# Rotated adaptive convolution, then focused linear attention with a depthwise term

A Trainium2 kernel in raw Bass, and a series of changes to it. Each change is traced through the code, then its result is given.

For each of B images the kernel normalises X, convolves it with a rotated kernel held in BD, normalises again, and runs focused linear attention with a depthwise term and an output projection. All five engines run their own streams over units of 512 pixels: with C = 256 and a 64 by 64 image, NU = 8, NT = 32 and PAIRS = 16. PE multiplies into eight PSUM tensors, ACT and DVE evacuate and do the elementwise work, gpsimd forms low halves and residuals, and SP moves data. Buffers are reused in halves p or h, and counting semaphores order each reuse. Several semaphores get starting credits, so that a wait for count n + 1 stands for the use two steps earlier.

## The inputs

The reference program's inputs, by name, type and shape:

~~~text
x: float32 [16, 256, 64, 64]
L0_conv_base_kernel: float32 [8, 32, 32, 3, 3]
L0_conv_ap_w1: float32 [64, 256]
L0_conv_ap_b1: float32 [64]
L0_conv_ap_w2: float32 [8, 64]
L0_conv_ap_b2: float32 [8]
L0_conv_meta_w1: float32 [64, 256]
L0_conv_meta_b1: float32 [64]
L0_conv_meta_w2: float32 [256, 64]
L0_conv_meta_b2: float32 [256]
L1_conv_Wq: float32 [256, 256]
L1_conv_bq: float32 [256]
L1_conv_Wkv: float32 [512, 256]
L1_conv_bkv: float32 [512]
L1_conv_Wproj: float32 [256, 256]
L1_conv_bproj: float32 [256]
L1_conv_dwc_w: float32 [32, 1, 5, 5]
L1_conv_dwc_b: float32 [32]
L1_conv_scale_param: float32 [1, 1, 256]
~~~

## The kernel

This version passes the check below. Parts that the changes do not touch are left out, as marked.

~~~python
import concourse.bass as bass
from concourse import mybir
from contextlib import ExitStack
def conv_then_focused_attention(
    nc: bass.Bass,
    x: bass.AP,
    conv_w: bass.AP,
    mlp_w1: bass.AP,
    mlp_b1: bass.AP,
    mlp_w2: bass.AP,
    mlp_b2: bass.AP,
    wqkv: bass.AP,
    bqkv: bass.AP,
    head_scale: bass.AP,
    wproj: bass.AP,
    bproj: bass.AP,
    dw_rows: bass.AP,
    dw_taps: bass.AP,
    dw_b: bass.AP,
    out: bass.AP,
):
    f32, f16, bf16 = mybir.dt.float32, mybir.dt.float16, mybir.dt.bfloat16
    ALU = mybir.AluOpType
    ACT = mybir.ActivationFunctionType
    AX = mybir.AxisListType
    RMAX = bass.bass_isa.ReduceOp.max
    B, C, N = x.shape
    P = 128
    HALVES = C // P
    IMG = 64
    UNIT = 512
    NU = N // UNIT
    TPU = UNIT // P
    NT = N // P
    HD = 32
    HEADS = C // HD
    HPH = HEADS // HALVES
    TAPS = 9
    STRIP = 16
    NS = IMG // STRIP
    SROWS, SCOLS = STRIP + 2, IMG + 2
    PROWS = SROWS // 2
    NPARTS = 2 * HALVES * NS
    CHUNKS = 2 * HALVES * NS
    PAIRS = 2 * NU
    XS = 64.0
    GN_EPS = 1e-5
    FOCUS_EPS = 1e-6
    TINY = 1e-30
    KVC = P + HPH
    QUARTER_PI = 0.7853981633974483
    HALF_PI = 1.5707963267948966
    ctx = ExitStack()
    with ctx:
        def sb(name, shape, dt=f32):
            return ctx.enter_context(nc.sbuf_tensor(name, shape, dt))
        def pb(name):
            return ctx.enter_context(nc.psum_tensor(name, [P, 512], f32))
        def sem(name):
            return ctx.enter_context(nc.semaphore(name))
        X = sb("X", [P, HALVES, N])
        XHL = sb("XHL", [P, 2, HALVES, N], f16)
        V = sb("V", [P, HD, 2, NT * HEADS], f16)
        FM = V[:, :, :, :].rearrange("p c a n -> p (c a n)").bitcast(f32).rearrange("p (c n) -> p c n", c=HD)
        TP = sb("TP", [P, HD, 3, 2, P], f16)
        WQ = sb("WQ", [P, 2, HALVES, 3 * C], f16)
        BQ = sb("BQ", [P, 3 * C], f16)
        ONES = sb("ONES", [P, P], f16)
        WP = sb("WP", [P, 2, HALVES, C], f16)
        FL = sb("FL", [P, C])
        BD = sb("BD", [P, 2, HALVES, TAPS, P], f16)
        ZEROS = BD[0:32, 0, 0, 0:2, 32:32 + P // 2 + 1]
        KB = sb("KB", [P, HALVES, TAPS, HD])
        W1 = sb("W1", [P, HALVES, P])
        W2 = sb("W2", [P, C])
        GM = sb("GM", [P, P])
        ID = sb("ID", [P, P])
        KVS = sb("KVS", [P, HALVES, KVC])
        COEF = sb("COEF", [P, TAPS, HALVES * TAPS])
        WK = sb("WK", [P, 3 * 1024])
# ... lines 81 to 83 left out
        SN = 2 * 2 * SROWS * SCOLS // 2
        S = WK[:, 0:SN].bitcast(f16).rearrange("p (g a r c) -> p g a r c", g=2, a=2, r=SROWS)
        VT = sb("VT", [P, 2, 2, HALVES, P + 2])
        QT = VT[:, :, :, :, :].rearrange("p a b c d -> p (a b c d)")[:, 0:1024].rearrange(
            "p (a h n) -> p a h n", a=2, h=HALVES)
        XN = sb("XN", [P, 2, PROWS * IMG])
        ROT = XN[:, 0, :].rearrange("p (h t o) -> p h t o", h=HALVES, t=TAPS)
        RTMP = XN[:, 1, :].rearrange("p (h t o) -> p h t o", h=HALVES, t=TAPS)
        O = sb("O", [P, 2, 2 * C])
        OT = sb("OT", [P, 2, HALVES, UNIT], f16)
        Y = sb("Y", [P, HALVES, UNIT])
        TR = sb("TR", [P, UNIT])
        B1 = sb("B1", [P, 1])
        B2 = sb("B2", [P, 2, HALVES])
        BP = sb("BP", [P, HALVES])
        DWB = sb("DWB", [P, HD])
        CK = sb("CK", [P, 2])
        XX = sb("XX", [P, 2, TAPS])
        ST = sb("ST", [P, HALVES, NU, 6])
        MV = sb("MV", [P, HALVES, 2])
        GS = sb("GS", [P, 8, HALVES])
        MEAN, DEV, SPREAD, VAR, ROOT, STD, RSTD, POOLED = (GS[:, i, :] for i in range(8))
        PR = sb("PR", [P, 9, HALVES])
        SC0, BI0, SC1, BI1, MODA, STDN, CBN, STDC, CBC = (PR[:, i, :] for i in range(9))
        HID = sb("HID", [P, 3])
        ZB = sb("ZB", [P, 4, HALVES])
        SIN = sb("SIN", [P, 3, HALVES])
        TT = sb("TT", [P, 2, HALVES, TAPS])
        TW = sb("TW", [P, 3, 2, HALVES * TAPS])
        S2 = sb("S2", [P, TPU])
        S6 = sb("S6", [P, TPU])
        RATIO = sb("RATIO", [P, 2, TPU])
        NORM = sb("NORM", [P, TPU])
        Z = sb("Z", [P, 2, HEADS])
        SCAL = sb("SCAL", [P, 24])
        def col(i):
            return SCAL[:, i:i + 1]
# ... lines 121 to 123 left out
        F = [pb("F0"), pb("F1")]
        VA = [pb("VA0"), pb("VA1")]
        T = [pb("T0"), pb("T1")]
        PP = pb("PP")
        SM = pb("SM")
        w_in = sem("w_in")
        taps_in = sem("taps_in")
        x_in = sem("x_in")
        y_out = [sem("y_out0"), sem("y_out1")]
        set_dve = sem("set_dve")
        set_act = sem("set_act")
# ... lines 135 to 155 left out
        conv_full, x1_rdy = sem("conv_full"), sem("x1_rdy")
        f_full, f_max, f_sq = sem("f_full"), sem("f_max"), sem("f_sq")
        f_cube, f_six, f_ratio, f_root = sem("f_cube"), sem("f_six"), sem("f_ratio"), sem("f_root")
        k_scaled, cube_used = sem("k_scaled"), sem("cube_used")
        v_full, v_hi, v_true, v_lo = sem("v_full"), sem("v_hi"), sem("v_true"), sem("v_lo")
        ones_rdy = sem("ones_rdy")
        state_full, state_rdy = sem("state_full"), sem("state_rdy")
        dw_full, fm_rdy = sem("dw_full"), sem("fm_rdy")
        qt_rdy, attn_full, o_rdy = sem("qt_rdy"), sem("attn_full"), sem("o_rdy")
        ot_full, oh_rdy, ol_rdy = sem("ot_full"), sem("oh_rdy"), sem("ol_rdy")
        y_full, y_act, y_rdy = sem("y_full"), sem("y_act"), sem("y_rdy")
        tr_rdy, kept = sem("tr_rdy"), sem("kept")
        L_CR, X1_CR, MAX_CR, CUBE_CR, USED_CR, SIX_CR = 2, 2, 2, 2, 2, 4
        VLO_CR, FM_CR, O_CR, OL_CR, YA_CR = 2, 2, 2, 2, 1
        N_W = 12
        N_CHAIN = 59
        block = ctx.enter_context(nc.Block())
        VF = V[:, :, :, :].rearrange("p c a n -> p (c a n)").bitcast(f32)
        wq32 = VF[:, 0:1536].rearrange("p (h n) -> p h n", h=HALVES)
        bq32 = VF[:, 1536:2304]
        sc32 = VF[:, 2304:2560]
        wp32 = VF[:, 2560:3072].rearrange("p (h n) -> p h n", h=HALVES)
        dt32 = VF[:, 3072:3872]
        W_A, W_B, W_C, W_D, W_E, W_F = (VF[:, 4096 + 256 * i:4352 + 256 * i] for i in range(6))
        bh16 = VF[:, 6144:6528].bitcast(f16)
        bl16 = VF[:, 6528:6912].bitcast(f16)
        dsum = VF[:, 6912:6944]
        CH2 = HD // 2
        TS = XHL[:, :, :, :].rearrange("p a h n -> p (a h n)").bitcast(f32)[:, 0:CH2 * 3 * P].rearrange(
            "p (c k n) -> p c k n", c=CH2, k=3)
        REVS = CH2 * 3 * P // 512
        REV = XN[:, 1, 0:P]
        TPM = TP[:, :, :, :, :].rearrange("p c k a n -> p (c k) a n")
        def strip_rows(s, p):
            lo, hi = PROWS * p, PROWS * (p + 1)
            if s == 0 and p == 0:
                lo = 1
            if s == NS - 1 and p == 1:
                hi -= 1
            return lo, hi, STRIP * s - 1 + lo
        def carry(eng):
            eng.sem_inc(carried, 1)
        @block.sync
        def _(sp):
            sp.dma_start(wq32, wqkv.rearrange("(h p) n -> p h n", p=P)).then_inc(w_in, 16)
            sp.dma_start(bq32, bqkv[0, :].partition_broadcast(P)).then_inc(w_in, 16)
            sp.dma_start(sc32, head_scale[0, :].partition_broadcast(P)).then_inc(w_in, 16)
            sp.dma_start(wp32, wproj.rearrange("(h p) n -> p h n", p=P)).then_inc(w_in, 16)
            sp.dma_start(dt32, dw_taps[0, :].partition_broadcast(P)).then_inc(w_in, 16)
            sp.dma_start(DWB[:, :], dw_b[0, :].partition_broadcast(P)).then_inc(w_in, 16)
            sp.dma_start(KB[:, :, :, :], conv_w.rearrange("(h p) t o -> p h t o", p=P)).then_inc(w_in, 16)
            sp.dma_start(W1[:, :, :], mlp_w1.rearrange("(h p) n -> p h n", p=P)).then_inc(w_in, 16)
            sp.dma_start(W2[:, :], mlp_w2).then_inc(w_in, 16)
            sp.dma_start(B1[:, :], mlp_b1).then_inc(w_in, 16)
            sp.dma_start(B2[:, :, :].rearrange("p k h -> p (k h)"), mlp_b2).then_inc(w_in, 16)
            sp.dma_start(BP[:, :], bproj).then_inc(w_in, 16)
            xv = x.rearrange("b (h p) n -> b p h n", p=P)
            ov = out.rearrange("b (h p) n -> b p h n", p=P)
            def load(c, u):
                sp.dma_start(X[:, :, bass.ds(u * UNIT, UNIT)],
                             xv[bass.ds(c, 1), :, :, bass.ds(u * UNIT, UNIT)].rearrange("b p h n -> p (b h) n")
                             ).then_inc(x_in, 16)
            def store(b, u):
                for h in range(HALVES):
                    sp.wait_ge(y_rdy, (b * NU + u) * HALVES + h + 1)
                    sp.dma_start(ov[bass.ds(b, 1), :, h, bass.ds(u * UNIT, UNIT)].rearrange("b p n -> p (b n)"),
                                 Y[:, h, :]).then_inc(y_out[h], 16)
            def load_next(c, u):
                sp.wait_ge(xn_rdy, (c - 1) * 2 * NPARTS + NPARTS + HALVES * (u + 1))
                load(c, u)
            with sp.Fori(0, NU) as u:
                load(0, u)
            for rnd in range(2):
                if rnd == 1:
                    sp.wait_ge(rev_full, REVS)
                for rin in range(2):
                    for rout in range(2):
                        for k in range(3):
                            dy = 2 * (k - 1) + rin - rout + 3
                            src = bass.AP(dw_rows.tensor, (rnd * CH2 * 7 + dy) * P,
                                          [[1, IMG], [7 * P, CH2], [1, IMG]])
                            sp.dma_start(TS[IMG * rin:IMG * (rin + 1), :, k, IMG * rout:IMG * (rout + 1)],
                                         src).then_inc(taps_in, 16)
            with sp.Fori(0, NU) as u:
                load_next(1, u)
            with sp.Fori(0, B - 2) as b:
                with sp.Fori(0, NU) as u:
                    store(b, u)
                    load_next(b + 2, u)
            for b in (B - 2, B - 1):
                with sp.Fori(0, NU) as u:
                    store(b, u)
            for h in range(HALVES):
                sp.wait_ge(y_out[h], 16 * B * NU)
        @block.gpsimd
        def _(pool):
            g = nc.gpsimd
            g.memset(ID[:, :], 0.0).then_inc(set_pool, 1)
            g.memset(GM[:, :], 1.0 / 8).then_inc(set_pool, 1)
            pool.wait_ge(set_pool, 2)
            g.affine_select(out=ID[:, :], in_=ID[:, :], compare_op=ALU.not_equal, fill=1.0, base=0,
                            pattern=[[-1, P]], channel_multiplier=1).then_inc(set_pool, 1)
            gv = GM[:, :].rearrange("p (g e) -> p g e", e=8)
            g.affine_select(out=gv, in_=gv, compare_op=ALU.is_ge, fill=0.0, base=0,
                            pattern=[[-8, P // 8], [0, 8]], channel_multiplier=1).then_inc(set_pool, 1)
            pool.wait_ge(set_pool, 4)
            g.affine_select(out=gv, in_=gv, compare_op=ALU.is_ge, fill=0.0, base=7,
                            pattern=[[8, P // 8], [0, 8]], channel_multiplier=-1).then_inc(set_pool, 1)
            g.memset(REV, 0.0).then_inc(set_pool, 1)
            for k in (IMG - 1, 3 * IMG - 1):
                pool.wait_ge(set_pool, 6 + k // IMG // 2)
                g.affine_select(out=REV, in_=REV, compare_op=ALU.not_equal, fill=1.0, base=-k,
                                pattern=[[1, P]], channel_multiplier=1).then_inc(set_pool, 1)
            pool.wait_ge(set_dve, 1)
            g.partition_all_reduce(SCAL[:, 0:4], S6[:, 0:4], P, RMAX).then_inc(set_pool, 1)
            pool.sem_inc(l_rdy, L_CR)
            pool.wait_ge(ready, 1)
            def low(n, dst, hi, src):
                pool.wait_ge(xn_rdy, n + 1)
                pool.wait_ge(h_rdy, n + 1)
                carry(pool)
                g.tensor_tensor(dst, src, hi, ALU.subtract).then_inc(l_rdy, 1)
            def conv_inputs(c, first):
                if not first:
                    pool.wait_ge(cube_used, (c - 1) * 2 * PAIRS + PAIRS + USED_CR)
                    carry(pool)
                for h in range(HALVES):
                    for s in range(NS):
                        i = h * NS + s
                        gi = c * HALVES * NS + i
                        if not first or i >= 2:
                            pool.wait_ge(conv_full, 2 * gi - 2)
                            carry(pool)
                        buf = S[:, i % 2, :, :, :]
                        for e in (0, SCOLS - 1):
# ... lines 291 to 294 left out
                        else:
                            pool.sem_inc(border, 1)
                        for p in range(2):
                            lo, hi, _ = strip_rows(s, p)
                            low(c * 2 * NPARTS + 2 * i + p, buf[:, 1, lo:hi, 1:SCOLS - 1],
                                buf[:, 0, lo:hi, 1:SCOLS - 1],
                                XN[:, p, 0:(hi - lo) * IMG].rearrange("p (r c) -> p r c", c=IMG))
            def attn_inputs(c, u, first):
                for h in range(HALVES):
                    if not first:
                        pool.wait_ge(tr_rdy, ((c - 1) * NU + u + 1) * HALVES)
                        pool.wait_ge(f_full, (c - 1) * 2 * PAIRS + PAIRS + 2 * (u + 1))
                    low(c * 2 * NPARTS + NPARTS + HALVES * u + h, XHL[:, 1, h, bass.ds(u * UNIT, UNIT)],
                        XHL[:, 0, h, bass.ds(u * UNIT, UNIT)], XN[:, h, 0:UNIT])
            def residual(b, u):
                for h in range(HALVES):
                    pool.wait_ge(y_rdy, (b * NU + u) * HALVES + h)
                    carry(pool)
                    g.tensor_tensor(TR[:, :], XHL[:, 0, h, bass.ds(u * UNIT, UNIT)],
                                    XHL[:, 1, h, bass.ds(u * UNIT, UNIT)], ALU.add).then_inc(tr_rdy, 1)
            def batch(b, last):
                pool.wait_ge(attn_full, b * NT)
                carry(pool)
                g.memset(VT[:, :, :, :, P:P + 1], 1.0).then_inc(ones_rdy, 1)
                if not last:
                    conv_inputs(b + 1, False)
                    with pool.Fori(0, NU) as u:
                        residual(b, u)
                        attn_inputs(b + 1, u, False)
                else:
                    with pool.Fori(0, NU) as u:
                        residual(b, u)
            conv_inputs(0, True)
            with pool.Fori(0, NU) as u:
                attn_inputs(0, u, True)
            with pool.Fori(0, B - 1) as b:
                batch(b, False)
            batch(B - 1, True)
        @block.vector
        def _(dve):
            v = nc.vector
            steps = [0, 0]
            def setup(ins):
                steps[0] += 1
                ins.then_inc(chain, 1)
                dve.wait_ge(chain, steps[0])
            for t in (ONES, BQ, KVS, BD, HID):
                setup(v.memset(t[:], XS if t is ONES else 0.0))
            setup(v.memset(CK[:, :], HALF_PI))
            for t in range(TAPS):
                setup(v.memset(XX[:, 0, t:t + 1], float(t % 3 - 1)))
                setup(v.memset(XX[:, 1, t:t + 1], float(t // 3 - 1)))
            for s, n in ((x1_rdy, X1_CR), (f_max, MAX_CR), (f_cube, CUBE_CR), (v_lo, VLO_CR), (o_rdy, O_CR),
                         (ol_rdy, OL_CR), (cube_used, USED_CR)):
                dve.sem_inc(s, n)
            dve.wait_ge(w_in, 16 * N_W)
            setup(v.tensor_scalar(W_A, sc32, -1.0, None, ALU.mult))
            setup(v.tensor_tensor(W_A, W_A, sc32, ALU.min))
            dve.sem_inc(soft_rdy, 1)
            dve.wait_ge(set_act, 1)
            v.tensor_scalar(W_D, W_C, 1.0, None, ALU.add).then_inc(soft_rdy, 1)
            dve.wait_ge(soft_rdy, 2)
            setup(v.tensor_scalar(W_B, W_D, -1.0, None, ALU.add))
            setup(v.tensor_scalar(W_F, W_B, 0.0, None, ALU.is_equal))
            setup(v.tensor_tensor(W_B, W_B, W_F, ALU.add))
            setup(v.reciprocal(W_B, W_B))
            setup(v.tensor_tensor(W_B, W_B, W_C, ALU.mult))
            dve.wait_ge(set_act, 2)
# ... lines 363 to 385 left out
            setup(v.tensor_reduce(s_t, dsum, AX.X, ALU.max))
            dve.sem_inc(set_dve, 1)
            dve.wait_ge(set_pool, 9)
            def over(dst, src, top):
                setup(v.tensor_scalar(dst, src, TINY, None, ALU.max))
                setup(v.reciprocal(dst, dst))
                if top != 1.0:
                    setup(v.tensor_scalar(dst, dst, top, None, ALU.mult))
# ... lines 394 to 418 left out
            for src, hi, lo, a in ((wq32, WQ[:, 0], WQ[:, 1], a_w), (wp32, WP[:, 0], WP[:, 1], a_p),
# ... lines 420 to 422 left out
                setup(v.tensor_tensor(lo, src, hi, ALU.subtract))
            setup(v.tensor_copy(BQ[0:1, :], bh16[0:1, :]))
            setup(v.tensor_copy(BQ[32:33, :], bl16[32:33, :]))
            dve.sem_inc(ready, 1)
            for i in range(2 * REVS):
                dve.wait_ge(tp_act, i + 1)
# ... lines 429 to 432 left out
            def link(c, ins):
                steps[1] += 1
                ins.then_inc(chain, 1)
                dve.wait_ge(chain, c * N_CHAIN + base + steps[1])
# ... lines 437 to 463 left out
            def rotation(c):
                v.tensor_tensor(POOLED, DEV, RSTD, ALU.mult).then_inc(pooled_rdy, 1)
                dve.wait_ge(hid_mm, c + 1)
                link(c, v.tensor_tensor(HID[:, 2:3], SM[:, 4:5], B1[:, :], ALU.add))
                for k in range(2):
                    r = slice(64 * k, 64 * k + 64)
                    v.tensor_scalar(HID[r, k:k + 1], HID[r, 2:3], 0.0, None, ALU.max).then_inc(hid_rdy, 1)
                dve.wait_ge(z_mm, c + 1)
                v.tensor_tensor(ZB[:, 0:2, :], SM[:, 8:12].rearrange("p (h k) -> p k h", k=2), B2[:, :, :],
# ... lines 473 to 492 left out
                for j in range(TAPS):
# ... lines 494 to 497 left out
                    if j:
                        link(c, v.tensor_tensor(ROT, ROT, RTMP, ALU.add))
                dve.sem_inc(rot_rdy, 1)
                dve.wait_ge(bd_hi, 4 * (c + 1))
                for q in range(4):
                    r = slice(32 * q, 32 * q + 32)
                    v.tensor_tensor(BD[r, 1, :, :, r], ROT[r], BD[r, 0, :, :, r], ALU.subtract).then_inc(bd_lo, 1)
            def x_stats(c, u):
                for h in range(HALVES):
                    v.bn_stats(ST[:, h, bass.ds(u, 1), :].rearrange("p u s -> p (u s)"),
                               X[:, h, bass.ds(u * UNIT, UNIT)]).then_inc(stats_rdy, 1)
            def conv_steps(c, first):
                if not first:
                    dve.wait_ge(cube_used, (c - 1) * 2 * PAIRS + PAIRS + USED_CR)
                def high(i):
                    s = i % NS
# ... lines 514 to 545 left out
            def floor_max(n, p):
                dve.wait_ge(f_full, n + 1)
                fl = FL[:, :].unsqueeze(1).broadcast_to([P, 2, C])
                v.tensor_tensor(K0[:, p, :].rearrange("p (t n) -> p t n", t=2),
                                F[p][:, :].rearrange("p (t n) -> p t n", t=2), fl, ALU.max).then_inc(f_max, 1)
            def cube(n, p):
                dve.wait_ge(f_sq, 2 * (n + 1))
                dve.wait_ge(cube_used, n + 1)
                dve.wait_ge(f_six, 2 * n + 2)
                v.tensor_tensor(K3[:, p, :], K2[:, p, :], K0[:, p, :], ALU.mult).then_inc(f_cube, 1)
            def ratio(g, a, b):
                dve.wait_ge(f_six, 4 * (g + 1) + SIX_CR)
                v.reciprocal(RATIO[:, 1, :], b[:, :]).then_inc(f_ratio, 1)
                dve.wait_ge(f_ratio, 2 * g + 1)
                v.tensor_tensor(RATIO[:, 0, :], a[:, :], RATIO[:, 1, :], ALU.mult).then_inc(f_ratio, 1)
# ... lines 561 to 570 left out
                    for t in range(2):
                        dst = bass.ds((u * TPU + 2 * p + t) * HEADS, HEADS)
                        last = v.scalar_tensor_tensor(
                            V[:, :, 1, dst], VA[p][:, t * C:(t + 1) * C].rearrange("p (c h) -> p c h", c=HD), v_fac,
                            V[:, :, 0, dst], ALU.mult, ALU.subtract)
                    last.then_inc(v_lo, 1)
                ratio(b * 2 * NU + u, S2, S6)
                dve.wait_ge(f_root, b * 2 * NU + u + 1)
                for p in range(2):
                    for t in range(2):
                        ks = K3[:, p, t * C:(t + 1) * C]
                        last = v.tensor_scalar(ks, ks, NORM[:, 2 * p + t:2 * p + t + 1], None, ALU.mult)
                        last.then_inc(k_scaled, 1)
            def keep(b):
                dve.wait_ge(y_rdy, b * NU * HALVES)
                v.tensor_copy(PR[:, 7:9, :], PR[:, 5:7, :]).then_inc(kept, 1)
            def state(b):
                dve.wait_ge(state_full, b + 1)
                for h in range(HALVES):
                    o_v, o_d = (HPH, 0) if h == 0 else (0, P)
                    for q in range(HPH):
                        r = slice(32 * q, 32 * q + 32)
                        v.tensor_copy(KVS[r, h, o_v + q:o_v + P:HPH], T[h][r, q:P:HPH]).then_inc(state_rdy, 1)
                        v.tensor_copy(KVS[r, h, o_d + q:o_d + q + 1], T[h][r, P:P + 1]).then_inc(state_rdy, 1)
            def attend(b, u, t):
                i = b * NT + u * TPU + t
                p, a = t // 2, VA[t % 2]
                dve.wait_ge(attn_full, i + 1)
                if t == 0:
                    dve.wait_ge(f_root, b * 2 * NU + NU + u + 1)
                zt = Z[:, t % 2, :]
                zh = zt.rearrange("p (h f) -> p h f", h=HALVES)
                av = a[:, :]
                den = bass.AP(av.tensor, av.offset, [list(av.ap[0]), [KVC + P, HALVES], [1, HPH]])
                v.tensor_scalar(zh, den, NORM[:, t:t + 1], None, ALU.add).then_inc(z_rdy, 1)
                dve.wait_ge(z_rdy, 3 * i + 1)
                v.reciprocal(zt, zt).then_inc(z_rdy, 1)
                dve.wait_ge(z_rdy, 3 * i + 2)
                o = O[:, p, (t % 2) * C:(t % 2 + 1) * C]
                v.tensor_tensor(o.rearrange("p (c h f) -> p h c f", c=HD, h=HALVES),
                                a[:, HPH:HPH + C].rearrange("p (h c f) -> p h c f", h=HALVES, c=HD),
                                zh.unsqueeze(2).broadcast_to([P, HALVES, HD, HPH]), ALU.mult).then_inc(z_rdy, 1)
                dve.wait_ge(z_rdy, 3 * i + 3)
                oc = o.rearrange("p (c e) -> p c e", c=HD)
                v.tensor_tensor(oc, oc, FM[:, :, bass.ds((u * TPU + t) * HEADS, HEADS)], ALU.add).then_inc(o_rdy, 1)
            def finish(b, u, h):
                e = (b * NU + u) * HALVES + h
                dve.wait_ge(y_act, e + 1 + YA_CR)
                dve.wait_ge(tr_rdy, e + 1)
                v.scalar_tensor_tensor(Y[:, h, :], TR[:, :], STDC[:, h:h + 1], Y[:, h, :], ALU.mult,
                                       ALU.add).then_inc(y_rdy, 1)
            def low_out(b, u, p):
                m = b * PAIRS + 2 * u + p
                dve.wait_ge(oh_rdy, m + 1)
                hi, lo = (OT[:, i, :, 2 * P * p:2 * P * (p + 1)] for i in range(2))
                v.scalar_tensor_tensor(lo, T[p][:, :].rearrange("p (h n) -> p h n", h=HALVES), a_o, hi, ALU.mult,
                                       ALU.subtract).then_inc(ol_rdy, 1)
            def phase_q(b, u, q, att, fin, nxt):
                n0 = b * 2 * PAIRS + PAIRS + 2 * u
# ... lines 630 to 648 left out
            def batch(b, last):
                keep(b)
                with dve.Fori(0, NU // 2) as u:
                    phase_kv(b, u)
                if not last:
                    dve.wait_ge(x_in, 16 * NU * (b + 2))
                    carry(dve)
                with dve.Fori(NU // 2, NU) as u:
                    phase_kv(b, u)
                    if not last:
                        x_stats(b + 1, 2 * (u - NU // 2))
                        x_stats(b + 1, 2 * (u - NU // 2) + 1)
                state(b)
                if not last:
                    dve.wait_ge(l_rdy, (b + 1) * 2 * NPARTS + L_CR)
                    steps[1] = 0
                    statistics(b + 1, 0)
                    rotation(b + 1)
                    conv_steps(b + 1, False)
                for u in range(2):
                    if u == 1:
                        dve.wait_ge(fm_rdy, HD * (b + 1) + FM_CR)
                    phase_q(b, u, True, u > 0, False, False)
                    if u == 0 and not last:
                        statistics(b + 1, 1)
                        assert steps[1] == N_CHAIN, steps
                with dve.Fori(2, NU) as u:
                    phase_q(b, u, True, True, True, not last)
                phase_q(b, NU, False, True, True, not last)
                phase_q(b, NU + 1, False, False, True, not last)
# ... lines 679 to 693 left out
        def _(act):
# ... lines 695 to 699 left out
            act.wait_ge(ready, 1)
            for s, n in ((f_six, SIX_CR), (fm_rdy, FM_CR), (y_act, YA_CR)):
                act.sem_inc(s, n)
            for i in range(2 * REVS):
                act.wait_ge(rev_full, i + 1)
                a.activation(TPM[:, 4 * i:4 * i + 4, 0, :], F[i % 2][:, :].rearrange("p (m n) -> p m n", m=4),
                             ACT.Copy, scale=a_t).then_inc(tp_act, 1)
            def root(n):
                act.wait_ge(var_rdy, n + 1)
                a.activation(ROOT, VAR, ACT.Sqrt).then_inc(root_rdy, 1)
# ... lines 710 to 717 left out
            def kernels(c):
                act.wait_ge(rot_rdy, c + 1)
                for q in range(4):
                    r = slice(32 * q, 32 * q + 32)
                    a.copy(BD[r, 0, :, :, r], ROT[r]).then_inc(bd_hi, 1)
            def conv_inputs(c):
                act.wait_ge(norm_rdy, 2 * c + 1)
# ... lines 725 to 729 left out
                            lo, hi, row = strip_rows(s, p)
                            act.wait_ge(l_rdy, n + 1)
                            a.activation(XN[:, p, 0:(hi - lo) * IMG],
                                         X[:, h, row * IMG:(row + hi - lo) * IMG], ACT.Identity,
                                         scale=SC0[:, h:h + 1], bias=BI0[:, h:h + 1]).then_inc(xn_rdy, 1)
            def attn_inputs(c, u):
                for h in range(HALVES):
                    n = c * 2 * NPARTS + NPARTS + HALVES * u + h
                    act.wait_ge(l_rdy, n + 1)
                    a.activation(XN[:, h, 0:UNIT], X[:, h, bass.ds(u * UNIT, UNIT)], ACT.Identity,
                                 scale=SC1[:, h:h + 1], bias=BI1[:, h:h + 1]).then_inc(xn_rdy, 1)
            def squares(n, p):
                act.wait_ge(f_max, n + 1 + MAX_CR)
                act.wait_ge(f_cube, n + 1)
                act.wait_ge(f_six, 2 * n + 2)
                for t in range(2):
                    ts = slice(t * C, (t + 1) * C)
                    a.activation(K2[:, p, ts], K0[:, p, ts], ACT.Square, scale=inv_a,
                                 accum_out=S2[:, 2 * p + t:2 * p + t + 1]).then_inc(f_sq, 1)
            def sixths(n, p):
                act.wait_ge(f_cube, n + 1 + CUBE_CR)
                for t in range(2):
                    a.activation(K2[:, p, t * C:(t + 1) * C], K3[:, p, t * C:(t + 1) * C], ACT.Square, scale=inv_a,
                                 accum_out=S6[:, 2 * p + t:2 * p + t + 1]).then_inc(f_six, 1)
            def norms(g, factor):
                act.wait_ge(f_ratio, 2 * (g + 1))
                a.activation(NORM[:, :], RATIO[:, 0, :], ACT.Sqrt, scale=factor).then_inc(f_root, 1)
            def phase_kv(b, u):
                n0 = b * 2 * PAIRS + 2 * u
# ... lines 759 to 767 left out
                for p in range(2):
                    act.wait_ge(cube_used, n0 + p + 1)
                    for t in range(2):
                        last = a.activation(
# ... lines 772 to 776 left out
                    sixths(n0 + p, p)
                norms(b * 2 * NU + u, inv_a2)
            def depthwise(b, c):
                n = b * HD + c
                for q in range(2):
                    act.wait_ge(dw_full, n + q + 1)
                    a.activation(FM[:, bass.ds(c + q, 1), :].rearrange("p c n -> p (c n)"), F[q][:, 0:NT * HEADS],
                                 ACT.Identity, scale=fm_fac, bias=DWB[:, bass.ds(c + q, 1)]).then_inc(fm_rdy, 1)
            def transposed_q(b, u, p):
                act.wait_ge(cube_used, b * 2 * PAIRS + PAIRS + 2 * u + p + 1 + USED_CR)
                a.copy(QT[:, p, :, :], T[p][:, :].rearrange("p (h n) -> p h n", h=HALVES)).then_inc(qt_rdy, 1)
            def output(b, u, h):
                e = (b * NU + u) * HALVES + h
                act.wait_ge(y_full, e + 1)
                act.wait_ge(y_out[h], 16 * (b * NU + u))
                a.activation(Y[:, h, :], PP[:, :], ACT.Identity, scale=out_fac, bias=CBC[:, h:h + 1]
                             ).then_inc(y_act, 1)
            def high_out(b, u, p):
                act.wait_ge(ot_full, b * PAIRS + 2 * u + p + 1)
                a.activation(OT[:, 0, :, 2 * P * p:2 * P * (p + 1)],
                             T[p][:, :].rearrange("p (h n) -> p h n", h=HALVES), ACT.Copy, scale=a_o
                             ).then_inc(oh_rdy, 1)
            def phase_q(b, u, q, att, fin, nxt):
                n0 = b * 2 * PAIRS + PAIRS + 2 * u
                for p in range(2):
                    if att:
                        transposed_q(b, u - 1, p)
                    if q:
                        squares(n0 + p, p)
# ... lines 806 to 816 left out
            def batch(b, last):
                with act.Fori(0, NU) as u:
                    phase_kv(b, u)
                for g in range(4):
                    with act.Fori(0, HD // 8) as i:
                        depthwise(b, g * (HD // 4) + 2 * i)
                    if not last and g == 1:
                        root(2 * (b + 1))
                    if not last and g == 3:
                        squash(b + 1)
                if not last:
                    kernels(b + 1)
                    conv_inputs(b + 1)
                act.wait_ge(kept, b + 1)
                for u in range(2):
                    phase_q(b, u, True, u > 0, False, False)
                    if u == 0 and not last:
                        root(2 * (b + 1) + 1)
                if not last:
                    act.wait_ge(norm_rdy, 2 * (b + 1) + 2)
                with act.Fori(2, NU) as u:
                    phase_q(b, u, True, True, True, not last)
                phase_q(b, NU, False, True, True, not last)
                phase_q(b, NU + 1, False, False, True, not last)
# ... lines 841 to 852 left out
        def _(pe):
            t_ = nc.tensor
            def group_mean(c, layer):
                pe.wait_ge(mean_rdy, 2 * c + layer + 1)
                t_.matmul(SM[:, 0:2], GM[:, :], DEV, start=True, stop=True).then_inc(mean_mm, 1)
            def group_spread(c, layer):
                pe.wait_ge(spread_rdy, 2 * c + layer + 1)
                t_.matmul(SM[:, 2:4], GM[:, :], SPREAD, start=True, stop=True).then_inc(spread_mm, 1)
            def hidden(c):
                pe.wait_ge(pooled_rdy, c + 1)
                for h in range(HALVES):
                    last = t_.matmul(SM[:, 4:5], W1[:, h, :], POOLED[:, h:h + 1], start=(h == 0), stop=(h == 1))
                last.then_inc(hid_mm, 1)
            def heads(c):
                pe.wait_ge(hid_rdy, 2 * (c + 1))
                for h in range(HALVES):
                    o = 8 + 2 * h
                    last = t_.matmul(SM[:, o:o + 2], W2[:, h * P:(h + 1) * P], HID[:, 0:2], start=True, stop=True)
                last.then_inc(z_mm, 1)
            PASSES = ((0, 0), (0, 1), (1, 0))
            def convolution(c):
                with pe.Fori(0, HALVES) as h:
                    for s in range(NS):
# ... lines 876 to 879 left out
                        for q in range(2):
                            pe.wait_ge(x1_rdy, c * CHUNKS + 2 * i + q + 1)
                            k = 0
                            for wa, xa in PASSES:
                                for t in range(TAPS):
                                    y0 = 8 * q + t // 3
                                    last = t_.matmul(VA[q][:, :], BD[:, wa, bass.ds(h, 1), t, :].rearrange(
                                        "p h o -> p (h o)"), S[:, s % 2, xa, y0:y0 + 8, t % 3:t % 3 + IMG],
                                        start=(k == 0), stop=(k == 3 * TAPS - 1))
                                    k += 1
                            last.then_inc(conv_full, 1)
            def project(b, u, p, banks):
                for t in range(2):
# ... lines 893 to 898 left out
                    for bank, c0 in banks:
                        last = t_.matmul(bank[p][:, t * C:(t + 1) * C], ONES[:, :], BQ[:, c0:c0 + C],
                                         start=False, stop=True)
                        if t == 1:
                            last.then_inc(f_full if bank is F else v_full, 1)
            def accumulate_state(b, u):
                for p in range(2):
# ... lines 906 to 908 left out
                    for t in range(2):
                        for h in range(HALVES):
                            last = t_.matmul(T[h][:, 0:P + 1], K3[:, p, t * C + h * P:t * C + (h + 1) * P],
                                             VT[:, p, t, h, 0:P + 1], start=False, stop=False)
                    last.then_inc(cube_used, 1)
            def phase_kv(b, u, kv, acc):
                if kv:
# ... lines 916 to 923 left out
            def depthwise(b, c):
                for q in range(2):
                    pe.wait_ge(fm_rdy, b * HD + c + q + 1)
                    k = 0
                    for d in (1, 0, 2):
                        lo, hi = max(0, 1 - d) * HEADS, (NT - max(0, d - 1)) * HEADS
                        for ta, va in PASSES:
                            sh = (d - 1) * HEADS
# ... lines 932 to 938 left out
            def transpose_q(b, u, p):
                n = b * 2 * PAIRS + PAIRS + 2 * u + p
                pe.wait_ge(f_cube, n + 1 + CUBE_CR)
                pe.wait_ge(ol_rdy, b * PAIRS + 2 * u + p + 1)
                for h in range(HALVES):
                    for t in range(2):
                        last = t_.transpose(T[p][:, (2 * h + t) * P:(2 * h + t + 1) * P],
                                            K3[:, p, t * C + h * P:t * C + (h + 1) * P], ID[:, :])
                last.then_inc(cube_used, 1)
            def attention(b, u, p):
                pe.wait_ge(qt_rdy, b * PAIRS + 2 * u + p + 1)
                for t in range(2):
                    pe.wait_ge(o_rdy, b * NT + u * TPU + 2 * p + t + 1)
                    for h in range(HALVES):
                        last = t_.matmul(VA[t][:, h * KVC:(h + 1) * KVC], QT[:, p, h, t * P:(t + 1) * P],
                                         KVS[:, h, :], start=True, stop=True)
                    last.then_inc(attn_full, 1)
            def transpose_o(b, u, p):
                pe.wait_ge(o_rdy, b * NT + u * TPU + 2 * p + 2 + O_CR)
                for h in range(HALVES):
                    for t in range(2):
                        last = t_.transpose(T[p][:, (2 * h + t) * P:(2 * h + t + 1) * P],
                                            O[:, p, t * C + h * P:t * C + (h + 1) * P], ID[:, :])
                last.then_inc(ot_full, 1)
            def output(b, u, h):
                pe.wait_ge(ol_rdy, b * PAIRS + 2 * (u + 1) + OL_CR)
                pe.wait_ge(y_act, (b * NU + u) * HALVES + h + 1)
                k = 0
                for kk in range(HALVES):
                    for wa, xa in PASSES:
                        last = t_.matmul(PP[:, :], WP[:, wa, kk, h * P:(h + 1) * P], OT[:, xa, kk, :],
                                         start=(k == 0), stop=(k == 5))
                        k += 1
                last.then_inc(y_full, 1)
            def phase_q(b, u, q, att, fin):
                def queries(p):
                    if q:
                        pe.wait_ge(f_max, b * 2 * PAIRS + PAIRS + 2 * u + p + 1)
                        project(b, u, p, ((F, 0),))
# ... lines 978 to 993 left out
            def batch(b, last):
                pe.wait_ge(ol_rdy, b * PAIRS + OL_CR)
                for h in range(HALVES):
                    t_.matmul(T[h][:, 0:P + 2], ONES[0:32, :], ZEROS, start=True, stop=False)
                phase_kv(b, 0, True, False)
                pe.wait_ge(ones_rdy, b + 1)
                carry(pe)
                with pe.Fori(1, NU) as u:
                    phase_kv(b, u, True, True)
                accumulate_state(b, NU - 1)
                for h in range(HALVES):
                    fin = t_.matmul(T[h][:, 0:P + 2], ONES[0:32, :], ZEROS, start=False, stop=True)
                fin.then_inc(state_full, 1)
                pe.wait_ge(v_lo, PAIRS * (b + 1) + VLO_CR)
                pe.wait_ge(f_max, b * 2 * PAIRS + PAIRS + MAX_CR)
                carry(pe)
                for g in range(4):
                    with pe.Fori(0, HD // 8) as i:
                        depthwise(b, g * (HD // 4) + 2 * i)
                    if not last:
                        (group_mean, group_spread, lambda c, _: hidden(c), lambda c, _: heads(c))[g](b + 1, 0)
                if not last:
                    pe.wait_ge(bd_lo, 4 * (b + 2))
                    carry(pe)
                    convolution(b + 1)
                    pe.wait_ge(x1_rdy, CHUNKS * (b + 2) + X1_CR)
                pe.wait_ge(fm_rdy, HD * (b + 1) + FM_CR)
                pe.wait_ge(state_rdy, 4 * HPH * (b + 1))
                for u in range(2):
                    phase_q(b, u, True, u > 0, False)
                    if u == 0 and not last:
                        group_mean(b + 1, 1)
                        group_spread(b + 1, 1)
                with pe.Fori(2, NU) as u:
                    phase_q(b, u, True, True, True)
                phase_q(b, NU, False, True, True)
                phase_q(b, NU + 1, False, False, True)
# ... lines 1031 to 1052 left out
def kernel(x, L0_conv_base_kernel, L0_conv_ap_w1, L0_conv_ap_b1, L0_conv_ap_w2, L0_conv_ap_b2, L0_conv_meta_w1,
# ... lines 1054 to 1059 left out
    B, C, H, W = x.shape
    G, HD = L0_conv_base_kernel.shape[0:2]
# ... lines 1062 to 1084 left out
    args = [nc.dram_tensor(n, v.shape, mb.dt.from_np(v.dtype), kind="ExternalInput").ap() for n, v in arrays.items()]
    out = nc.dram_tensor("out", (B, C, H * W), mb.dt.float32, kind="ExternalOutput").ap()
# ... lines 1087 to 1090 left out
~~~

## The check

Each version is built for the chip and then run in the instruction-level simulator with its race detector on. The run must end, and the outputs must be finite and agree with the reference within bounds. A version can fail by a data race (a PSUM bank conflict among them), a semaphore race, a deadlock, NaN or inf, wrong values, a read of memory that it has not written, or a refusal by the build. The simulator fills memory that was never written with NaN and refuses most reads of bytes that still belong to an earlier tile.

## Change 1, to the kernel above

~~~diff
--- before.py
+++ after.py
@@ -167,6 +167,7 @@
         tr_rdy, kept = sem("tr_rdy"), sem("kept")
         L_CR, X1_CR, MAX_CR, CUBE_CR, USED_CR, SIX_CR = 2, 2, 2, 2, 2, 4
         VLO_CR, FM_CR, O_CR, OL_CR, YA_CR = 2, 2, 2, 2, 1
+        Y_CR, AT_CR, OUT_CR = 1, 1, 1
         N_W = 12
         N_CHAIN = 59
         block = ctx.enter_context(nc.Block())
@@ -197,6 +198,8 @@
             eng.sem_inc(carried, 1)
         @block.sync
         def _(sp):
+            for h in range(HALVES):
+                sp.sem_inc(y_out[h], 16 * OUT_CR)
             sp.dma_start(wq32, wqkv.rearrange("(h p) n -> p h n", p=P)).then_inc(w_in, 16)
             sp.dma_start(bq32, bqkv[0, :].partition_broadcast(P)).then_inc(w_in, 16)
             sp.dma_start(sc32, head_scale[0, :].partition_broadcast(P)).then_inc(w_in, 16)
@@ -217,7 +220,7 @@
                              ).then_inc(x_in, 16)
             def store(b, u):
                 for h in range(HALVES):
-                    sp.wait_ge(y_rdy, (b * NU + u) * HALVES + h + 1)
+                    sp.wait_ge(y_rdy, (b * NU + u) * HALVES + h + 1 + Y_CR)
                     sp.dma_start(ov[bass.ds(b, 1), :, h, bass.ds(u * UNIT, UNIT)].rearrange("b p n -> p (b n)"),
                                  Y[:, h, :]).then_inc(y_out[h], 16)
             def load_next(c, u):
@@ -246,7 +249,7 @@
                 with sp.Fori(0, NU) as u:
                     store(b, u)
             for h in range(HALVES):
-                sp.wait_ge(y_out[h], 16 * B * NU)
+                sp.wait_ge(y_out[h], 16 * (B * NU + OUT_CR))
         @block.gpsimd
         def _(pool):
             g = nc.gpsimd
@@ -308,7 +311,7 @@
                         XHL[:, 0, h, bass.ds(u * UNIT, UNIT)], XN[:, h, 0:UNIT])
             def residual(b, u):
                 for h in range(HALVES):
-                    pool.wait_ge(y_rdy, (b * NU + u) * HALVES + h)
+                    pool.wait_ge(y_rdy, (b * NU + u) * HALVES + h + Y_CR)
                     carry(pool)
                     g.tensor_tensor(TR[:, :], XHL[:, 0, h, bass.ds(u * UNIT, UNIT)],
                                     XHL[:, 1, h, bass.ds(u * UNIT, UNIT)], ALU.add).then_inc(tr_rdy, 1)
@@ -345,7 +348,8 @@
                 setup(v.memset(XX[:, 0, t:t + 1], float(t % 3 - 1)))
                 setup(v.memset(XX[:, 1, t:t + 1], float(t // 3 - 1)))
             for s, n in ((x1_rdy, X1_CR), (f_max, MAX_CR), (f_cube, CUBE_CR), (v_lo, VLO_CR), (o_rdy, O_CR),
-                         (ol_rdy, OL_CR), (cube_used, USED_CR)):
+                         (ol_rdy, OL_CR), (cube_used, USED_CR),
+                         (y_rdy, Y_CR), (attn_full, AT_CR)):
                 dve.sem_inc(s, n)
             dve.wait_ge(w_in, 16 * N_W)
             setup(v.tensor_scalar(W_A, sc32, -1.0, None, ALU.mult))
@@ -582,7 +586,7 @@
                         last = v.tensor_scalar(ks, ks, NORM[:, 2 * p + t:2 * p + t + 1], None, ALU.mult)
                         last.then_inc(k_scaled, 1)
             def keep(b):
-                dve.wait_ge(y_rdy, b * NU * HALVES)
+                dve.wait_ge(y_rdy, b * NU * HALVES + Y_CR)
                 v.tensor_copy(PR[:, 7:9, :], PR[:, 5:7, :]).then_inc(kept, 1)
             def state(b):
                 dve.wait_ge(state_full, b + 1)
@@ -595,7 +599,7 @@
             def attend(b, u, t):
                 i = b * NT + u * TPU + t
                 p, a = t // 2, VA[t % 2]
-                dve.wait_ge(attn_full, i + 1)
+                dve.wait_ge(attn_full, i + 1 + AT_CR)
                 if t == 0:
                     dve.wait_ge(f_root, b * 2 * NU + NU + u + 1)
                 zt = Z[:, t % 2, :]
@@ -788,7 +792,7 @@
             def output(b, u, h):
                 e = (b * NU + u) * HALVES + h
                 act.wait_ge(y_full, e + 1)
-                act.wait_ge(y_out[h], 16 * (b * NU + u))
+                act.wait_ge(y_out[h], 16 * (b * NU + u + OUT_CR))
                 a.activation(Y[:, h, :], PP[:, :], ACT.Identity, scale=out_fac, bias=CBC[:, h:h + 1]
                              ).then_inc(y_act, 1)
             def high_out(b, u, p):
~~~

The change adds starting credits to y_rdy, attn_full and y_out and raises most of the waits on these semaphores by the same amounts. Two things are to be checked: whether the wait on attn_full in the gpsimd batch still orders its memset of VT after the last attention that reads QT, and whether each wait on y_rdy and y_out still stands for the same finished work.

`VT` has 2 * 2 * 2 * 130 = 1040 floats per partition and `QT` is the first 1024. The memset writes offsets 128 + 130k, seven of them inside `QT`. `pool.wait_ge(attn_full, b * NT)` keeps its number while AT_CR adds 1, so it passes after 32b - 1 attentions. Earlier in the same stream, however, `residual(b - 1, 7)` with h = 1 waited for y_rdy >= 16b, which is 16b - 1 finishes. That finish needs y_act, y_full and the `output` matmuls of unit 7. Those matmuls wait for 16b low_outs, so for 16b transpose_o calls, so for o_rdy from all 32b attends, each behind its attention. The memset stays ordered, and for b = 0 nothing has read `QT`.

y_rdy starts at Y_CR = 1, and `store`, `residual` and `keep` each ask for one more, so they still stand for e + 1, e and 16b finishes. y_out[h] starts at 16, and `output` and the final wait each ask for 16 more, still b * NU + u and B * NU landed stores.

Verdict: it passes the check.

Result: the version passed the check.

## Change 2, to the kernel above

~~~diff
--- before.py
+++ after.py
@@ -741,7 +741,6 @@
             def squares(n, p):
                 act.wait_ge(f_max, n + 1 + MAX_CR)
                 act.wait_ge(f_cube, n + 1)
-                act.wait_ge(f_six, 2 * n + 2)
                 for t in range(2):
                     ts = slice(t * C, (t + 1) * C)
                     a.activation(K2[:, p, ts], K0[:, p, ts], ACT.Square, scale=inv_a,
~~~

The change removes the wait on f_six from squares on the scalar engine. Two things are to be checked: whether the remaining waits on f_max and f_cube order the writes of K2[:, p] by squares after those of the sixths that last used that half, and whether ratio has read S2 before squares overwrites its columns for the next unit.

`squares(n, p)` writes K2[:, p], and `sixths(n, p)` writes it as scratch, both on ACT. With CUBE_CR = 2, `act.wait_ge(f_cube, n + 1)` shows that cube(n - 2) has read the half, and f_max shows floor_max(n); neither names sixths(n - 2). The unit boundary does. `phase_kv` ends with `norms(b * 2 * NU + u, inv_a2)`, which waits for f_ratio >= 2 * (g + 1). `ratio` starts at f_six >= 4 * (g + 1) + SIX_CR, when all 4(g + 1) sixths increments are in.

In `phase_kv` S2 is read by the second instruction of `ratio`, whose increment completes the 2 * (g + 1) that `norms` waits for, so the next unit's squares find S2 free. In the query units, note who raises f_six: `sixths` and the starting `act.sem_inc`, both on ACT. Waiting for them told ACT nothing about a read on the vector engine, so the order of S2 behind `ratio`, which the passing kernel needs, never rested on the deleted line. That order brings the sixths along, because `ratio` waited for them.

Verdict: it passes the check.

Result: the version passed the check.

## Change 3, to the kernel above

~~~diff
--- before.py
+++ after.py
@@ -338,14 +338,14 @@
                 steps[0] += 1
                 ins.then_inc(chain, 1)
                 dve.wait_ge(chain, steps[0])
-            for t in (ONES, BQ, KVS, BD, HID):
+            for t in (ONES, BQ, KVS, BD):
                 setup(v.memset(t[:], XS if t is ONES else 0.0))
             setup(v.memset(CK[:, :], HALF_PI))
             for t in range(TAPS):
                 setup(v.memset(XX[:, 0, t:t + 1], float(t % 3 - 1)))
                 setup(v.memset(XX[:, 1, t:t + 1], float(t // 3 - 1)))
             for s, n in ((x1_rdy, X1_CR), (f_max, MAX_CR), (f_cube, CUBE_CR), (v_lo, VLO_CR), (o_rdy, O_CR),
-                         (ol_rdy, OL_CR), (cube_used, USED_CR)):
+                         (ol_rdy, OL_CR)):
                 dve.sem_inc(s, n)
             dve.wait_ge(w_in, 16 * N_W)
             setup(v.tensor_scalar(W_A, sc32, -1.0, None, ALU.mult))
~~~

The change takes HID out of the setup memsets and cube_used out of the list of semaphores that the vector engine credits at the start. Two things are to be checked: whether every element of HID[:, 0:2] that the matmuls of heads read has been written, and whether cube_used reaches the counts that cube, phase_kv and transposed_q wait for.

In `rotation`, HID[:, 2:3] is written on all partitions, but the loop over k writes `HID[r, k:k + 1]` with r = 0:64 for k = 0 and r = 64:128 for k = 1. Rows 64 to 127 of column 0 and rows 0 to 63 of column 1 got their zeros from the setup memset that included HID. `heads` passes `HID[:, 0:2]` over all 128 partitions as the moving operand, so half of those 256 elements are now memory that nothing wrote. On a chip, stale contents would enter the sums over W2.

cube_used starts at 0 instead of USED_CR = 2, which is a second fault: `cube(0, 0)` waits for 1, while `accumulate_state`, which raises it, multiplies the K3 that this cube writes. HID is met first. The convolution of image 0 takes its weights from BD, whose high half `kernels(0)` fills behind rot_rdy. `rotation(0)` gives rot_rdy only after z_mm, which the matmuls of `heads` raise. The first cube works on projections made after that convolution, so the read of unwritten HID ends the run.

Verdict: it reads memory that it has not written, or goes out of bounds.

Result: the version read memory that it had not written, or went out of bounds.

~~~text
RuntimeError: Attempt to read data for sbuf tensor HID (id: 40) accessed memory that's partially uninitialized
~~~

## Change 4, on top of change 1

~~~diff
--- before.py
+++ after.py
@@ -249,7 +249,7 @@
                 with sp.Fori(0, NU) as u:
                     store(b, u)
             for h in range(HALVES):
-                sp.wait_ge(y_out[h], 16 * (B * NU + OUT_CR))
+                sp.wait_ge(y_out[h], 16 * B * NU)
         @block.gpsimd
         def _(pool):
             g = nc.gpsimd
@@ -316,7 +316,7 @@
                     g.tensor_tensor(TR[:, :], XHL[:, 0, h, bass.ds(u * UNIT, UNIT)],
                                     XHL[:, 1, h, bass.ds(u * UNIT, UNIT)], ALU.add).then_inc(tr_rdy, 1)
             def batch(b, last):
-                pool.wait_ge(attn_full, b * NT)
+                pool.wait_ge(attn_full, b * NT + AT_CR)
                 carry(pool)
                 g.memset(VT[:, :, :, :, P:P + 1], 1.0).then_inc(ones_rdy, 1)
                 if not last:
~~~

The change lowers the final waits of the sync engine on y_out by the credit and raises the wait on attn_full in the gpsimd batch by AT_CR. Two things are to be checked: whether the gpsimd batch's wait is met exactly when all attention of the earlier images is done, and whether the final waits on y_out cover the last store of each half of Y.

attn_full starts at AT_CR = 1, and `attention` adds one per t: 2 for each p, 4 for each unit, 32 for each image. `pool.wait_ge(attn_full, b * NT + AT_CR)` asks for 32b + 1, which is the credit and the 32b attentions of images 0 to b - 1. For b = 0 the credit alone meets it. This place holds, and its count is exact.

y_out[h] starts at 16 * OUT_CR = 16, and each of the B * NU stores of half h adds 16, so the full total is 16 * (B * NU + 1). The final `sp.wait_ge(y_out[h], 16 * B * NU)` is reached by the credit and B * NU - 1 stores. `output` for the last unit asks for 16 * (B * NU - 1 + OUT_CR), the same number, so it does not cover the last store either. The Trainium skill's page "DMA: Bandwidth & Descriptors" takes only the full increment as proof that data has landed. SP can therefore end while the last transfers from Y[:, 0] and Y[:, 1] are in flight, and their increments are left unawaited on both halves.

Verdict: it fails with a semaphore race.

Result: the version failed with a semaphore race.

~~~text
SemaphoreRace: The program ends on core 0 but no engine of the core is ordered after these semaphore increments. Wait for each on core 0 before the program ends (a plain Pool drain also waits for Pool's own DMAs):
  semaphore $103 y_out0: SP (I-245) (incremented it to 2064)
  semaphore $104 y_out1: SP (I-253) (incremented it to 2064)
~~~

## Change 5, on top of change 1

~~~diff
--- before.py
+++ after.py
@@ -316,7 +316,7 @@
                     g.tensor_tensor(TR[:, :], XHL[:, 0, h, bass.ds(u * UNIT, UNIT)],
                                     XHL[:, 1, h, bass.ds(u * UNIT, UNIT)], ALU.add).then_inc(tr_rdy, 1)
             def batch(b, last):
-                pool.wait_ge(attn_full, b * NT)
+                pool.wait_ge(attn_full, b * NT + AT_CR)
                 carry(pool)
                 g.memset(VT[:, :, :, :, P:P + 1], 1.0).then_inc(ones_rdy, 1)
                 if not last:
~~~

The change raises the wait on attn_full at the head of the gpsimd batch by AT_CR. Two things are to be checked: whether attn_full reaches b * NT + AT_CR for every b without needing work that itself waits for ones_rdy, and whether the memset of VT then starts only after the last attention of the previous image has read QT.

attn_full holds the credit of 1 from the vector engine's setup, and PE adds 32 per image through `attention`. For b = 0 the wait asks for 1, which the credit gives. For b >= 1 it asks for 32b + 1, so 32b attentions, all of images 0 to b - 1. They lie in PE's earlier batches, ahead of `pe.wait_ge(ones_rdy, b + 1)`, so none needs the memset of this batch. Besides, gpsimd has just passed `residual(b - 1, 7)`, whose y_rdy >= 16b stands behind the `output` matmuls of unit 7 and so behind o_rdy from all 32b attends. The wait is already met on arrival.

Each increment sits on the h = 1 matmul, the last reader of `QT` for its t. The Trainium skill's page "TensorE: Matmul & The Clock Gate" says that matmuls start and end in program order, so count 32b + 1 covers every read. The memset writes offsets 128 + 130k of `VT`, seven of which lie in the 1024 floats of `QT`, and it is issued only after that count.

Verdict: it passes the check.

Result: the version passed the check.

## Change 6, on top of change 5

~~~diff
--- before.py
+++ after.py
@@ -745,7 +745,6 @@
             def squares(n, p):
                 act.wait_ge(f_max, n + 1 + MAX_CR)
                 act.wait_ge(f_cube, n + 1)
-                act.wait_ge(f_six, 2 * n + 2)
                 for t in range(2):
                     ts = slice(t * C, (t + 1) * C)
                     a.activation(K2[:, p, ts], K0[:, p, ts], ACT.Square, scale=inv_a,
~~~

The change deletes from squares on the scalar engine its wait on f_six, leaving the waits on f_max and f_cube. Two things are to be checked: whether S2 has been read by ratio before squares accumulates into the same columns again, and whether the earlier sixths that write K2[:, p] are known to be complete when squares writes that half.

`squares` accumulates into S2[:, 2 * p + t], and in `phase_kv` `ratio` reads all four columns in its second instruction, which gives f_ratio its count 2 * (g + 1). `norms` waits on ACT for that count, and `phase_kv` ends with `norms(b * 2 * NU + u, inv_a2)`, so each following unit's squares come after the read. In the query units the deleted wait had no part in this order. f_six is raised by `sixths` and the starting `act.sem_inc` on ACT itself, so waiting for it gave ACT no knowledge of a vector engine read. The order on S2 that the version it starts from needs in order to pass is still there.

K2[:, p] was last written by sixths(n - 2, p) of the unit before. f_cube >= n + 1, less CUBE_CR = 2, shows only that cube(n - 2) has read the half, so f_max and f_cube do not name that write. `ratio`, however, begins at f_six >= 4 * (g + 1) + SIX_CR, after all 4(g + 1) increments of `sixths`. Being after `ratio`, the new squares are also after those completed writes.

Verdict: it passes the check.

Result: the version passed the check.

## Change 7, on top of change 1

~~~diff
--- before.py
+++ after.py
@@ -348,8 +348,7 @@
                 setup(v.memset(XX[:, 0, t:t + 1], float(t % 3 - 1)))
                 setup(v.memset(XX[:, 1, t:t + 1], float(t // 3 - 1)))
             for s, n in ((x1_rdy, X1_CR), (f_max, MAX_CR), (f_cube, CUBE_CR), (v_lo, VLO_CR), (o_rdy, O_CR),
-                         (ol_rdy, OL_CR), (cube_used, USED_CR),
-                         (y_rdy, Y_CR), (attn_full, AT_CR)):
+                         (ol_rdy, OL_CR)):
                 dve.sem_inc(s, n)
             dve.wait_ge(w_in, 16 * N_W)
             setup(v.tensor_scalar(W_A, sc32, -1.0, None, ALU.mult))
~~~

The change removes the vector engine's starting increments of cube_used, y_rdy and attn_full and leaves the waits on them as they are. Two things are to be checked: whether cube_used still reaches the count that the first cube waits for, and whether the waits that include Y_CR and AT_CR, in keep, residual, store and attend, can be met by the increments that remain.

cube_used now starts at 0. `cube(0, 0)` asks for `n + 1` = 1, and `accumulate_state`, the first to raise it, reads the K3 that this cube writes. The credit of USED_CR = 2 was what let cubes 0 and 1 run, so this wait has become unmeetable. It is not the first reached: in the vector engine's `batch`, `keep(b)` stands ahead of the loop over `phase_kv`.

`keep(0)` waits for y_rdy >= 0 * NU * HALVES + Y_CR = 1, and y_rdy is 0. `finish` raises it, on the same engine, for attention results that need the cubes issued after `keep`. The vector engine thus waits for an instruction later in its own stream. The rest follows: floor_max(0) is never issued, f_max stays at MAX_CR = 2, and `squares(0, 0)` on ACT needs 3. `store(0, 0)` on SP needs y_rdy >= 2, and gpsimd in `conv_inputs(1, False)` needs cube_used >= 16 + 2. The wait in `attend`, i + 1 + AT_CR, now also asks for one attention too many, but no `attend` is ever issued.

Verdict: it deadlocks.

Result: the version deadlocked.

~~~text
DeadlockException: Deadlock detected!
simulate(): machine quiescent with 6 timeline(s) still parked — deadlock:
  Core 0: DVE waits for an instruction of its own.
  The program has branches, so an instruction said to be still to come may never run.
  Core 0: DVE is stuck at I-1355 (TensorCopy, kernel.py:589): y_rdy (Sem166) is 0 and must be >= 1. DVE I-2423 (TensorScalarPtr, kernel.py:623) would add 1, but comes 415 instructions after this wait, on the same engine; 11 more instructions would add to it.
  Core 0: PE is stuck at I-8577 (FusedRegOps): f_max (Sem141) is 2 and must be >= 3. DVE I-1372 (TensorTensor, kernel.py:552) would add 1, but comes 4 instructions after I-1355, where DVE is stuck; 19 more instructions would add to it.
[cut]
~~~
